# A change to a kernel

A Trainium2 kernel in Tile. Each change is traced through the code before it is run; then its result is given, and at the end why.

## The inputs

From the reference program:

~~~python
kernel_name = 'mk_conv_preact_d4_conv_nchw32_f53d75'
~~~

The reference program's inputs, by name, type and shape:

~~~text
x: float32 [8, 32, 256, 256]
L0_conv_w1: float32 [32, 32, 3, 3]
L0_conv_b1: float32 [32]
L0_conv_g1: float32 [32]
L0_conv_beta1: float32 [32]
L0_conv_w2: float32 [32, 32, 3, 3]
L0_conv_b2: float32 [32]
L0_conv_g2: float32 [32]
L0_conv_beta2: float32 [32]
L1_conv_t_grid: float32 [1, 256]
L1_conv_x_grid: float32 [1, 256]
L1_conv_wp1r: float32 [32, 32, 4]
L1_conv_wp1i: float32 [32, 32, 4]
L1_conv_wp2r: float32 [32, 32, 4]
L1_conv_wp2i: float32 [32, 32, 4]
L1_conv_wrr: float32 [32, 32, 4, 4]
L1_conv_wri: float32 [32, 32, 4, 4]
L2_conv_pn_g: float32 [32]
L2_conv_pn_b: float32 [32]
L2_conv_k1_ln_g: float32 [16]
L2_conv_k1_ln_b: float32 [16]
L2_conv_k1_ws: float32 [16, 128]
L2_conv_k1_wb: float32 [16, 16]
L2_conv_k1_bb: float32 [16]
L2_conv_k2_ln_g: float32 [16]
L2_conv_k2_ln_b: float32 [16]
L2_conv_k2_ws: float32 [16, 128]
L2_conv_k2_wb: float32 [16, 16]
L2_conv_k2_bb: float32 [16]
L2_conv_k3_ln_g: float32 [32]
L2_conv_k3_ln_b: float32 [32]
L2_conv_k3_ws: float32 [32, 256]
L2_conv_k3_wb: float32 [32, 32]
L2_conv_k3_bb: float32 [32]
L2_conv_k4_ln_g: float32 [32]
L2_conv_k4_ln_b: float32 [32]
L2_conv_k4_ws: float32 [32, 256]
L2_conv_k4_wb: float32 [32, 32]
L2_conv_k4_bb: float32 [32]
~~~

## The kernel

This version passes the check below. Parts that the changes do not touch are left out, as marked.

~~~python
import math
from contextlib import ExitStack
import numpy as np
import concourse.bass as bass
import concourse.tile as tile
from concourse import mybir
from concourse._compat import with_exitstack
F32 = mybir.dt.float32
AF = mybir.ActivationFunctionType
ALU = mybir.AluOpType
AX = mybir.AxisListType
PSUM = bass.MemoryType.PSUM
DRAM = bass.MemoryType.DRAM
P = 128
NB = 8
NC = 32
H = W = 256
RB = 64
NPIX = RB * W
FD = 512
M1 = M2 = 4
SUB = 128
NGRID = 8
GN_EPS = 1e-5
BN_EPS = 1e-5
LN_EPS = 1e-5
NORM_EPS = 1e-5
CLIP = float(np.float32(1.0 - 1e-5))
RADIUS = float(np.arctanh(np.float64(np.float32(1.0 - 1e-4))))
ROUND = 1.5 * 2.0**23
LOG_SET = "natural_log_exp_and_others"
class Ctx:
    def __init__(self, tc, ins, const, stat):
        self.tc = tc
        self.nc = tc.nc
        self.ins = ins
        self.const = const
        self.stat = stat
        self.kept = {}
    def keep(self, name, pool=None):
        if name not in self.kept:
            src = self.ins[name]
            t = (pool or self.const).tile(list(src.shape), F32, name=f"k_{name}", tag=f"k_{name}", bufs=1)
            self.nc.sync.dma_start(t[:], src)
            if pool is not None:
                return t
            self.kept[name] = t
        return self.kept[name]
    def fill(self, name, value):
        if name not in self.kept:
            t = self.const.tile([P, 1], F32, name=f"f_{name}", tag=f"f_{name}")
            self.nc.gpsimd.memset(t[:], value)
            self.kept[name] = t
        return self.kept[name]
# ... lines 55 to 62 stand in the diff
def combine_stats(cx, psum, mv, avg, eps, scale, bias):
    nc = cx.nc
    s = lambda tag: cx.stat.tile([P, 1], F32, name=tag, tag=f"cs_{tag}", bufs=2)
    pm = psum.tile([P, 2, FD], F32, name="pm", tag="q")
    nc.tensor.matmul(pm[:, 0, 0:1], avg[:], mv[:, 0:1], start=True, stop=True)
    d, q, m, v = s("d"), s("q"), s("m"), s("v")
    nc.vector.tensor_copy(m[:], pm[:, 0, 0:1])
    nc.vector.tensor_tensor(d[:], mv[:, 0:1], m[:], ALU.subtract)
    nc.vector.scalar_tensor_tensor(q[:], d[:], d[:], mv[:, 1:2], ALU.mult, ALU.add)
    nc.tensor.matmul(pm[:, 1, 0:1], avg[:], q[:], start=True, stop=True)
    nc.vector.tensor_copy(v[:], pm[:, 1, 0:1])
    rsqrt_col(cx, scale, v[:], eps, "c")
    nc.vector.scalar_tensor_tensor(bias, m[:], -1.0, scale, ALU.mult, ALU.mult)
def flat(ap):
    return ap.rearrange("p a b -> p (a b)")
def cut_factor(cx, work, psum, sq, n):
    nc = cx.nc
    ones = cx.keep("ones32")
    pq = psum.tile([P, 2, FD], F32, name="pq", tag="q")
    for t in range(n // FD):
        nc.tensor.matmul(pq[:, t, :], ones[:], sq[:, t * FD : (t + 1) * FD], start=True, stop=True)
    s = work.tile([P, 2 * FD], F32, name="cut", tag="cut")
    nc.vector.tensor_scalar(s[:, :n], flat(pq)[:, :n], 1.0 / RADIUS**2, 1.0, ALU.mult, ALU.max)
    nc.scalar.activation(s[:, :n], s[:, :n], AF.Ln)
    nc.scalar.activation(s[:, :n], s[:, :n], AF.Exp, scale=-0.5)
    return s
def conv_and_cut(cx, work, psum, pad, wconv, bias, out_dram, bn):
    nc = cx.nc
    HP = P // 2
    for g in range(16):
        acc = psum.tile([P, 2, FD], F32, name="acc", tag="acc")
        for tap in range(9):
            dy, dx = divmod(tap, 3)
            for i in range(2):
                rows = slice(i * HP, (i + 1) * HP)
                for t in range(2):
                    r = 4 * g + 2 * t + dy
                    nc.tensor.matmul(
                        acc[t * HP : (t + 1) * HP, i, :],
                        wconv[rows, tap, rows],
                        pad[rows, r : r + 2, dx : dx + W],
# ... lines 104 to 106 left out
        sq = work.tile([P, 2 * FD], F32, name="sq", tag="sq", bufs=4)
# ... lines 108 to 125 left out
def artanh_over(cx, work, psum, squares):
    nc = cx.nc
    gather = cx.keep("gather")
    q = psum.tile([P, 2, FD], F32, name="pn", tag="q")
    for t, sq in enumerate(squares):
# ... lines 131 to 134 left out
    ln, w, f, p, z = (nt(x) for x in ("ln", "w", "f", "p", "z"))
# ... lines 136 to 154 left out
def first_pass(cx, x, v1):
    nc = cx.nc
    bn = cx.stat.tile([P, NB * 32, 6], F32, name="bn", tag="bn")
    vec = cx.keep("vec0")
    spread, halo, g8 = cx.keep("spread"), cx.keep("halo"), cx.keep("avg_gn")
    nc.scalar.preload_act_table_set(LOG_SET)
    with (
        cx.tc.tile_pool(name="padA", bufs=2) as padp,
        cx.tc.tile_pool(name="workA", bufs=2) as work,
        cx.tc.tile_pool(name="psA", bufs=2, space=PSUM) as psum,
    ):
        wconv = cx.keep("cw1", padp)
        for b in range(NB):
# ... lines 168 to 177 left out
            gs = cx.stat.tile([P, 32, 6], F32, name="gs", tag="gs", bufs=2)
            for t in range(32):
                nc.vector.bn_stats(gs[:, t, :], pad[:, 1 + 2 * t : 3 + 2 * t, 1 : W + 1])
            mv = cx.stat.tile([P, 2], F32, name="mv", tag="mv", bufs=2)
# ... lines 182 to 184 left out
            sc, nb = sb[:, 0:1], sb[:, 1:2]
            edge = pad[:, 0 : RB + 2 : RB + 1, 1 : W + 1]
            sq = work.tile([P, 2 * FD], F32, name="sq", tag="sq", bufs=4)
# ... lines 188 to 199 left out
            for g in range(4):
                squares = []
                for i in range(4):
                    r = 1 + 16 * g + 4 * i
                    rows = pad[:, r : r + 4, 1 : W + 1]
                    sq = work.tile([P, 2 * FD], F32, name="sq", tag="sq", bufs=4)
# ... lines 206 to 211 left out
                for i in range(4):
                    r = 1 + 16 * g + 4 * i
                    rows = pad[:, r : r + 4, 1 : W + 1]
# ... lines 215 to 226 left out
def batch_norm(cx, bn, gamma, beta, tag):
    nc = cx.nc
    mv = cx.stat.tile([P, 2], F32, name="bmv", tag=f"bmv{tag}")
    nc.vector.bn_aggr(mv[:], bn[:])
    sb = cx.stat.tile([P, 2], F32, name="bsb", tag=f"bsb{tag}")
    with cx.tc.tile_pool(name=f"psBN{tag}", bufs=1, space=PSUM) as psum:
# ... lines 233 to 236 left out
def second_pass(cx, v1, sb, v2):
    nc = cx.nc
    bn = cx.stat.tile([P, NB * 32, 6], F32, name="bn", tag="bn")
    vec, halo = cx.keep("vec0"), cx.keep("halo")
    sc, tb = sb[:, 0:1], sb[:, 1:2]
    with (
        cx.tc.tile_pool(name="padB", bufs=2) as padp,
        cx.tc.tile_pool(name="workB", bufs=2) as work,
        cx.tc.tile_pool(name="psB", bufs=2, space=PSUM) as psum,
# ... lines 246 to 259 left out
                sq = work.tile([P, 2 * FD], F32, name="sq", tag="sq", bufs=4)
# ... lines 261 to 277 left out
def third_pass(cx, v2, sb, x, x1):
    nc = cx.nc
    norms = cx.stat.tile([P, NB, 2], F32, name="norm1", tag="norm1")
    gather, spread = cx.keep("gather"), cx.keep("spread")
    sc, tb = sb[:, 0:1], sb[:, 1:2]
    NT = 8
    CH = NT * FD
    with (
        cx.tc.tile_pool(name="workC", bufs=2) as work,
        cx.tc.tile_pool(name="psC", bufs=2, space=PSUM) as psum,
# ... lines 288 to 291 left out
                sq = work.tile([P, 2 * FD], F32, name="sq", tag="sq", bufs=4)
# ... lines 293 to 311 left out
            gs = cx.stat.tile([P, 32, 6], F32, name="gs", tag="gs", bufs=2)
# ... lines 313 to 315 left out
                xt = work.tile([P, CH], F32, name="xt", tag="xt")
# ... lines 317 to 338 left out
            mv = cx.stat.tile([P, 2], F32, name="mv", tag="mv", bufs=2)
# ... lines 340 to 345 left out
    class View:
        def tile(self, shape, dtype, name, tag):
            return pool.tile(shape, dtype, name=name, tag="f")
    return View()
def spread_norms(cx, norms):
# ... lines 351 to 353 left out
    with (
        cx.tc.tile_pool(name="spw", bufs=2) as work,
        cx.tc.tile_pool(name="spp", bufs=2, space=PSUM) as psum,
# ... lines 357 to 365 left out
def laplace_forward(cx, x1, norms, scratch):
    nc = cx.nc
    KP = NC * M1
    with (
        cx.tc.tile_pool(name="g", bufs=1) as gp,
        cx.tc.tile_pool(name="wl", bufs=2) as work,
    ):
# ... lines 373 to 377 left out
        with cx.tc.tile_pool(name="pg", bufs=2, space=PSUM) as psum:
            for axis, grid in ((0, "L1_conv_x_grid"), (1, "L1_conv_t_grid")):
# ... lines 380 to 385 left out
                BL = 2 * FD
# ... lines 387 to 424 left out
        acc = gp.tile([NB * M1, 2, NC, 2, M2], F32, name="racc", tag="racc")
        nc.vector.memset(acc[:], 0.0)
        with (
            cx.tc.tile_pool(name="pz", bufs=1, space=PSUM) as psz,
            cx.tc.tile_pool(name="pt", bufs=2, space=PSUM) as pst,
        ):
            for i in range(NC):
                xs = work.tile([P, NB, W], F32, name="xs", tag="xs")
# ... lines 433 to 452 left out
                half = NB // 2
# ... lines 454 to 479 left out
def laplace_inverse(cx, x1, scratch, x2):
    nc = cx.nc
    KP = NC * M1
    BL = 4
    with (
        cx.tc.tile_pool(name="c1", bufs=1) as cp,
        cx.tc.tile_pool(name="e", bufs=2) as ep,
        cx.tc.tile_pool(name="wi", bufs=2) as work,
        cx.tc.tile_pool(name="pu", bufs=3, space=PSUM) as psu,
        cx.tc.tile_pool(name="po", bufs=3, space=PSUM) as pso,
    ):
# ... lines 491 to 509 left out
        for axis, grid in ((0, "L1_conv_x_grid"), (1, "L1_conv_t_grid")):
            nc.sync.dma_start(zgrid[:, axis, :], cx.ins[grid].to_broadcast([P, W]))
        st = cp.tile([P, NB, NC, 6], F32, name="st2", tag="st2")
        for blk in range(NC // BL):
            for axis in range(2):
                t = lambda tag: ep.tile([P, BL, W], F32, name=tag, tag=f"e_{tag}")
                mag, turn, k, cs, sn = (t(n) for n in ("mag", "turn", "k", "cs", "sn"))
# ... lines 517 to 545 left out
            for j in range(BL):
                i = blk * BL + j
                xt = work.tile([P, NB, 2 * W], F32, name="xt", tag="xt")
                nc.sync.dma_start(xt[:], x1[:, i].rearrange("b (y t) w -> y b (t w)", t=2))
                for b in range(NB):
                    pu = psu.tile([P, 2, W], F32, name="pu", tag="pu")
# ... lines 552 to 570 left out
                    nc.vector.bn_stats(st[:, b, i, :], xt[:, b, :])
                nc.sync.dma_start(x2[:, i].rearrange("b (y t) w -> y b (t w)", t=2), xt[:])
        return row_norms(cx, cp, psu, st)
def row_norms(cx, pool, psum, st):
    nc = cx.nc
    avg, pick = cx.keep("avg_all", pool), cx.keep("pick")
    n = NB * NC
    t = lambda tag: pool.tile([P, NB, NC], F32, name=tag, tag=f"rn_{tag}")
    mean, dif, var, pm = t("mean"), t("dif"), t("var"), t("pm")
    f2 = lambda x: x.rearrange("p b c -> p (b c)")
    s6 = st.rearrange("p b c s -> p (b c) s")
    col = lambda k: s6[:, :, k]
    nc.vector.tensor_tensor(f2(mean), col(1), col(4), ALU.add)
    nc.vector.tensor_scalar(f2(mean), f2(mean), 0.5, None, ALU.mult)
    nc.vector.tensor_tensor(f2(dif), col(1), col(4), ALU.subtract)
# ... lines 586 to 589 left out
    def average(src, out):
        p = psum.tile([P, 2, W], F32, name="pu", tag="pu")
        nc.tensor.matmul(p[:, 0, :n], avg[:], f2(src), start=True, stop=True)
        nc.vector.tensor_copy(f2(pm), p[:, 0, :n])
        pair = pm.rearrange("p b (g s) -> p (b g) s", s=2)
# ... lines 595 to 599 left out
    average(mean, m)
    nc.vector.tensor_tensor(f2(dif), f2(mean), f2(m), ALU.subtract)
    nc.vector.tensor_tensor(f2(dif), f2(dif), f2(dif), ALU.mult)
    nc.vector.tensor_tensor(f2(var), f2(var), f2(dif), ALU.add)
    average(var, v)
    rs, nb = t("rs"), t("nb")
    rsqrt_col(cx, f2(rs), f2(v), GN_EPS, "r")
    nc.vector.scalar_tensor_tensor(f2(nb), f2(m), -1.0, f2(rs), ALU.mult, ALU.mult)
    out = cx.stat.tile([P, NB, 2], F32, name="norm2", tag="norm2")
    for k, src in enumerate((rs, nb)):
# ... lines 610 to 812 stand in the diff
    n = R * W
    with cx.tc.tile_pool(name="wp", bufs=2) as work:
        for b in range(NB):
            rows = x3[b].rearrange("p (r w) -> p r w", w=W)
            dst = out[b].rearrange("c (rb r) w -> rb c (r w)", rb=4)
            for k in range(RB // R):
                raw = work.tile([P, R + 2, W], F32, name="raw", tag="raw")
                lo, hi = k * R - 1, k * R + R + 1
                if k == 0:
                    nc.gpsimd.memset(raw[0:32, 0, :], 0.0)
                    nc.sync.dma_start(raw[32:128, 0, :], rows[0:96, RB - 1, :])
                if hi > RB:
                    nc.gpsimd.memset(raw[96:128, R + 1, :], 0.0)
                    nc.sync.dma_start(raw[0:96, R + 1, :], rows[32:128, 0, :])
                a, z = max(lo, 0), min(hi, RB)
                nc.sync.dma_start(raw[:, a - lo : z - lo, :], rows[:, a:z, :])
# ... lines 829 to 831 left out
                nc.vector.tensor_scalar(
                    v[:, :, 1 : W + 1], raw[:], norms[:, b, 0:1], norms[:, b, 1:2], ALU.mult, ALU.add
# ... lines 834 to 838 left out
                acc = work.tile([P, R, W], F32, name="acc", tag="acc")
                first = True
                for dy, dx, near, far in ((1, 1, 128, 1), (1, 0, 64, 2), (1, -1, 32, 4), (0, 1, 16, 8)):
                    s = work.tile([P, R + 1, W + 2], F32, name="s", tag="s", bufs=3)
                    r0 = 0 if dy else 1
                    c0, c1 = (0, W + 1) if dx == 1 else (1, W + 1) if dx == 0 else (1, W + 2)
                    d = s[:, r0 : R + 1, c0:c1]
                    nc.gpsimd.tensor_tensor(
                        d, v[:, r0 + dy : R + 1 + dy, c0 + dx : c1 + dx], v[:, r0 : R + 1, c0:c1], ALU.subtract
                    )
                    nc.scalar.activation(d, d, AF.Sigmoid, scale=10.0)
                    here = s[:, 1 : R + 1, 1 : W + 1]
                    there = s[:, 1 - dy : R + 1 - dy, 1 - dx : W + 1 - dx]
                    t = acc if first else work.tile([P, R, W], F32, name="t", tag="t")
                    nc.vector.scalar_tensor_tensor(
                        t[:], here, float(near) / far, there, ALU.mult, ALU.subtract
                    )
                    if not first:
                        nc.vector.scalar_tensor_tensor(acc[:], t[:], float(far), acc[:], ALU.mult, ALU.add)
                    first = False
                fa = acc.rearrange("p r w -> p (r w)")
                nc.vector.tensor_scalar(fa, fa, 15.0, 1.0 / 255.0, ALU.add, ALU.mult)
                nc.vector.tensor_tensor(acc[:], acc[:], raw[:, 1 : R + 1, :], ALU.add)
                nc.sync.dma_start(dst[:, :, k * n : (k + 1) * n], fa)
@with_exitstack
def layers(ctx: ExitStack, tc: tile.TileContext, ins, out):
    const = ctx.enter_context(tc.tile_pool(name="const", bufs=1))
    stat = ctx.enter_context(tc.tile_pool(name="stat", bufs=1))
    dram = ctx.enter_context(tc.tile_pool(name="dram", bufs=1, space=DRAM))
    cx = Ctx(tc, ins, const, stat)
    image = lambda name, shape: [dram.tile(shape, F32, name=f"{name}{b}", tag=f"{name}{b}") for b in range(NB)]
    whole = lambda name: dram.tile([NB, NC, H, W], F32, name=name, tag=name)
    vec = cx.keep("vec0")
    v1, v2 = image("v1_", [P, NPIX]), image("v2_", [P, NPIX])
    bn = first_pass(cx, ins["x"], v1)
    sb = batch_norm(cx, bn, vec[:, 1:2], vec[:, 2:3], 1)
    bn = second_pass(cx, v1, sb, v2)
    sb = batch_norm(cx, bn, vec[:, 4:5], vec[:, 5:6], 2)
    x1 = whole("x1")
    norms = third_pass(cx, v2, sb, ins["x"], x1)
    tc.strict_bb_all_engine_barrier()
    scratch = dram.tile([2, NB * M1, NC * M2], F32, name="res1", tag="res1")
    x2 = whole("x2")
    laplace_forward(cx, x1, spread_norms(cx, norms), scratch)
    norms = laplace_inverse(cx, x1, scratch, x2)
# ... lines 884 to 890 stand in the diff
    p = np.arange(P)
    f = np.float32
# ... lines 893 to 902 stand in the diff
    out["quarter"] = np.full((P, P), 0.25, f)
    out["pick"] = (ch[:, None] == np.arange(32)[None, :]).astype(f)
    gather = np.zeros((P, 8, 32), f)
    for t in range(8):
        gather[p, t, 4 * t + p // 32] = 1.0
    out["gather"] = gather
    out["spread"] = np.ascontiguousarray(gather.transpose(2, 1, 0))
    halo = np.ones((P, 2), f)
    halo[:32, 0] = 0.0
    halo[96:, 1] = 0.0
    out["halo"] = halo
    turn = 2.0 * np.pi * np.outer(np.arange(SUB), np.arange(SUB)) / SUB
    out["dft_cos"] = np.cos(turn).astype(f)
    out["dft_sin"] = np.sin(turn).astype(f)
    out["dft_nsin"] = -out["dft_sin"]
    out["dft_freq"] = (2.0 * np.pi * np.fft.fftfreq(SUB)).astype(f)[:, None]
    out["mask_k"] = (p[:, None] // M1 == np.arange(NC)[None, :]).astype(f)
    return out
def _block_diagonal(blocks, where):
    out = np.zeros((P, blocks.shape[0], P), np.float32)
    for rows, cols in where:
        out[np.ix_(rows, range(blocks.shape[0]), cols)] = blocks.transpose(1, 0, 2)
    return out
def _laid_out(a):
    out = {"x": a["x"]}
    blocks = [np.arange(32) + 32 * rb for rb in range(4)]
    for k in (1, 2):
        taps = a[f"L0_conv_w{k}"].transpose(2, 3, 1, 0).reshape(9, NC, NC)
        out[f"cw{k}"] = _block_diagonal(taps, [(r, r) for r in blocks])
    names = [f"L0_conv_{n}{k}" for k in (1, 2) for n in ("b", "g", "beta")]
    out["vec0"] = np.tile(np.stack([a[n] for n in names], axis=1), (4, 1))
    for n in ("L1_conv_t_grid", "L1_conv_x_grid"):
        out[n] = a[n]
    poles = [f"L1_conv_wp{k}{c}" for k in (1, 2) for c in "ri"]
    for n in poles:
        out[n] = a[n]
    out["poles"] = np.stack([a[n].transpose(0, 2, 1).reshape(P, NC) for n in poles], axis=1)
    re, im = (a[f"L1_conv_wr{c}"].transpose(2, 0, 1, 3) for c in "ri")
    both = np.stack([np.stack([re, im], axis=3), np.stack([im, re], axis=3)], axis=2)
# ... lines 942 to 949 stand in the diff
    for k, (feat, block) in feature.items():
        ws, wb = a[f"L2_conv_k{k}_ws"], a[f"L2_conv_k{k}_wb"]
        o, i = wb.shape
        mats = np.concatenate([ws.reshape(o, i, NGRID).transpose(2, 1, 0), wb.T[None]], axis=0)
        where = []
        for blk in range(P // i):
            rows = np.flatnonzero(block == blk)
            where.append(rows[np.argsort(feat[rows])])
# ... lines 958 to 964 stand in the diff
    from concourse.bass_utils import run_bass_kernel_spmd
    arrays = {k: np.ascontiguousarray(v) for k, v in _laid_out({k: np.asarray(v) for k, v in inputs.items()}).items()}
    arrays.update(_constants())
    nc = bacc.Bacc("TRN2", target_bir_lowering=False, num_devices=1)
    ins = {k: nc.dram_tensor(f"in_{k}", v.shape, F32, kind="ExternalInput").ap() for k, v in arrays.items()}
    out = nc.dram_tensor("out_0", (NB, NC, H, W), F32, kind="ExternalOutput").ap()
    with tile.TileContext(nc) as tc:
        layers(tc, ins, out)
    r = run_bass_kernel_spmd(nc, [{f"in_{k}": v for k, v in arrays.items()}], core_ids=[0])
    return r.results[0]["out_0"]
~~~

## The check

Each version is built for the chip and then run in the instruction-level simulator with its race detector on. The run must end, and the outputs must be finite and agree with the reference within bounds. A version can fail by a data race, a semaphore race, a deadlock, NaN or inf, wrong values, a read of memory that it has not written, or a refusal by the build. The simulator fills memory that was never written with NaN and refuses most reads of bytes that still belong to an earlier tile. Tile gives a tile its slot at its first write; tiles of one tag take their slots in the order in which the code first writes them, while other ready work may be reordered; a deadlock over slots is found when the kernel is built. The race detector takes semaphore waits and drains, with what follows from them, as order. Queue order serves between TensorE's matmuls and transposes, except in the row-tile case below; on another engine it does not order a compute instruction's write after an earlier compute instruction's read, whatever the distance. It also counts as data races, when nothing orders them, two engines on one PSUM bank and 32-partition quadrant, reads included; two matmuls from different row tiles of one tiling mode into one bank and quadrant; and two Pool instructions in which different Q7 cores both read or both write the same 16 partitions, the cores being counted from each operand's start partition. A wait on an engine's compute instruction covers its earlier compute instructions. Most reads of SBUF or PSUM bytes last written under another tensor's name are refused, padding included.

## Change 1, to the kernel above

~~~diff
--- before.py
+++ after.py
@@ -55,8 +55,8 @@
 def rsqrt_col(cx, out, var, eps, tag):
     nc = cx.nc
     n = out.shape[-1]
-    ve = cx.stat.tile([P, n], F32, name="ve", tag=f"ve_{tag}", bufs=2)
-    half = cx.stat.tile([P, n], F32, name="half", tag=f"half_{tag}", bufs=2)
+    ve = cx.stat.tile([P, n], F32, name="ve", tag=f"ve_{tag}", bufs=1)
+    half = cx.stat.tile([P, n], F32, name="half", tag=f"half_{tag}", bufs=1)
     nc.vector.tensor_scalar(ve[:], var, eps, None, ALU.add)
     nc.gpsimd.memset(half[:], -0.5)
     nc.gpsimd.tensor_tensor(out, ve[:], half[:], ALU.pow)
@@ -610,203 +610,403 @@
         nc.vector.tensor_tensor(pm[:], src[:], pick[:].unsqueeze(1).to_broadcast([P, NB, NC]), ALU.mult)
         nc.vector.tensor_reduce(out[:, :, k], pm[:], AX.X, ALU.add)
     return out
-def layer_norm(cx, work, psum, src, center, mean):
-    nc = cx.nc
-    n = 2 * FD
-    pc = psum.tile([P, 2, FD], F32, name="pc", tag="q")
-    for t in range(2):
-        nc.tensor.matmul(pc[:, t, :], center[:], src[:, t * FD : (t + 1) * FD], start=True, stop=True)
-    sq = work.tile([P, n], F32, name="lsq", tag="lsq")
-    nc.scalar.activation(sq[:], flat(pc), AF.Square)
-    pv = psum.tile([P, 2, FD], F32, name="pv", tag="q")
-    for t in range(2):
-        nc.tensor.matmul(pv[:, t, :], mean[:], sq[:, t * FD : (t + 1) * FD], start=True, stop=True)
-    rs = work.tile([P, n], F32, name="lrs", tag="lrs")
-    nc.scalar.activation(rs[:], flat(pv), AF.Ln, bias=cx.fill("ln_eps", LN_EPS)[:])
-    nc.scalar.activation(rs[:], rs[:], AF.Exp, scale=-0.5)
-    out = work.tile([P, n], F32, name="lout", tag="lout")
-    nc.vector.tensor_tensor(out[:], flat(pc), rs[:], ALU.mult)
-    return out
+CHAINS = ((-3.5, 3), (-0.5, 3), (2.5, 2))
+BIG = 1e30
+UN = 4 * FD
+def interleave(a, b):
+    na, nb = len(a), len(b)
+    i = j = 0
+    while i < na or j < nb:
+        if j >= nb or (i < na and i * nb <= j * na):
+            a[i]()
+            i += 1
+        else:
+            b[j]()
+            j += 1
+def pipeline(jobs):
+    back = []
+    for job in jobs:
+        front, after = job()
+        interleave(back, front)
+        back = after
+    interleave(back, [])
 class Kan:
-    def __init__(self, cx, k, pool, center, mean):
+    def __init__(self, cx, k, pool, center, size, spread):
         nc = cx.nc
+        self.size, self.spread = size, spread
+        self.center = center
         self.w = cx.keep(f"kw{k}", pool)
         vec = cx.keep(f"kv{k}", pool)
         self.bias = vec[:, 2:3]
-        self.aff = pool.tile([P, 2], F32, name="aff", tag=f"aff{k}")
-        nc.vector.tensor_scalar(self.aff[:], vec[:, 0:2], 1.75, None, ALU.mult)
-        self.center, self.mean = center, mean
-def fast_kan(cx, work, psum, src, kan):
-    nc = cx.nc
-    n = 2 * FD
-    acc = psum.tile([P, 2, FD], F32, name="acc", tag="acc")
-    def add(k, rhs):
-        for t in range(2):
-            nc.tensor.matmul(
-                acc[:, t, :],
-                kan.w[:, k, :],
-                rhs[:, t * FD : (t + 1) * FD],
-                start=k == NGRID,
-                stop=k == NGRID - 1,
-            )
-    ln = layer_norm(cx, work, psum, src, kan.center, kan.mean)
-    sg = work.tile([P, n], F32, name="sg", tag="sg")
-    nc.vector.tensor_scalar(sg[:], src[:], -40.0, None, ALU.max)
-    nc.scalar.activation(sg[:], sg[:], AF.Exp, scale=-1.0)
-    nc.scalar.activation(sg[:], sg[:], AF.Ln, bias=1.0)
-    nc.scalar.activation(sg[:], sg[:], AF.Exp, scale=-1.0)
-    nc.gpsimd.tensor_tensor(sg[:], sg[:], src[:], ALU.mult)
-    add(NGRID, sg)
-    nc.vector.tensor_scalar(ln[:], ln[:], kan.aff[:, 0:1], kan.aff[:, 1:2], ALU.mult, ALU.add)
-    u2 = work.tile([P, n], F32, name="u2", tag="u2")
-    nc.gpsimd.tensor_tensor(u2[:], ln[:], ln[:], ALU.mult)
-    for j in range(NGRID):
-        c = j - 3.5
-        bs = work.tile([P, n], F32, name="bs", tag="bs", bufs=4)
-        nc.vector.scalar_tensor_tensor(bs[:], ln[:], 2.0 * c, u2[:], ALU.mult, ALU.subtract)
-        nc.scalar.activation(bs[:], bs[:], AF.Exp, bias=cx.fill(f"c2_{abs(c)}", -c * c)[:])
-        add(j, bs)
-    return acc
-def mixing(cx, x2, norms, x3, ydr, adr, ddr):
+        self.off = pool.tile([P, len(CHAINS) + 1], F32, name="off", tag=f"off{k}")
+        for d, (c, _) in enumerate(CHAINS):
+            nc.vector.tensor_scalar(self.off[:, d : d + 1], vec[:, 1:2], 1.75, -c, ALU.mult, ALU.add)
+        nc.vector.tensor_scalar(self.off[:, -1:], vec[:, 1:2], 3.5, None, ALU.mult)
+        self.centerg = pool.tile([P, P], F32, name="cg", tag=f"cg{k}")
+        nc.sync.dma_start(self.centerg[:], cx.ins[f"kg{k}"].to_broadcast([P, P]))
+        nc.vector.scalar_tensor_tensor(self.centerg[:], self.centerg[:], 1.75, center[:], ALU.mult, ALU.mult)
+        for c, m in CHAINS:
+            for e in range(1, m):
+                j = int(c + 3.5) + e
+                nc.vector.tensor_scalar(
+                    self.w[:, j, :], self.w[:, j, :], math.exp(-2 * e * c - e * e), None, ALU.mult
+                )
+class Mixer:
+    def __init__(self, cx, work, psum, cp):
+        self.cx, self.work, self.psum = cx, work, psum
+        self.gather = {n: cx.keep(f"gather{n}", cp) for n in (16, 32)}
+        self.spread = {n: cx.keep(f"spread{n}", cp) for n in (16, 32, "c")}
+        self.eps = cx.fill("ln_eps", LN_EPS)
+    def rstd(self, steps, src, center, size, spread, bias, then):
+        nc, work, psum = self.cx.nc, self.work, self.psum
+        gather, spread = self.gather[size], self.spread[spread]
+        sq = work.tile([P, UN], F32, name="lsq", tag="lsq", bufs=1)
+        rs = work.tile([P, P], F32, name="lrs", tag="lrs", bufs=2)
+        def centre(q):
+            cols = slice(q * FD, (q + 1) * FD)
+            pc = psum.tile([P, FD], F32, name="pc", tag="q", bufs=2)
+            nc.tensor.matmul(pc[:], center, src[:, cols], start=True, stop=True)
+            nc.scalar.activation(sq[:, cols], pc[:], AF.Square, bias=bias)
+        def narrow():
+            pn = psum.tile([P, FD], F32, name="pn", tag="q", bufs=2)
+            for m in range(4):
+                for j in range(4):
+                    nc.tensor.matmul(
+                        pn[32 * j : 32 * j + 32, :P],
+                        gather[:, m, :],
+                        sq[:, j * FD + m * P : j * FD + (m + 1) * P],
+                        start=m == 0,
+                        stop=m == 3,
+                    )
+            nc.scalar.activation(rs[:], pn[:, :P], AF.Ln, bias=self.eps[:])
+            nc.scalar.activation(rs[:], rs[:], AF.Exp, scale=-0.5)
+        def widen(q):
+            rows = slice(32 * q, 32 * q + 32)
+            pr = psum.tile([P, FD], F32, name="pr", tag="q", bufs=2)
+            for m in range(4):
+                nc.tensor.matmul(
+                    pr[:, m * P : (m + 1) * P], spread[rows, m, :], rs[rows, :], start=True, stop=True
+                )
+            then(q, pr)
+        for q in range(4):
+            steps.append(lambda q=q: centre(q))
+        steps.append(narrow)
+        for q in range(4):
+            steps.append(lambda q=q: widen(q))
+    def front(self, kan, get):
+        nc, work, psum = self.cx.nc, self.work, self.psum
+        steps = []
+        src = get
+        xs = work.tile([P, UN], F32, name="xs", tag="lsq", bufs=1)
+        es = [work.tile([P, UN], F32, name="e", tag="e", bufs=5) for _ in range(len(CHAINS) + 1)]
+        def scaled(q, pr):
+            cols = slice(q * FD, (q + 1) * FD)
+            nc.vector.tensor_tensor(xs[:, cols], src[:, cols], pr[:], ALU.mult)
+        self.rstd(steps, src, kan.center[:], kan.size, kan.spread, 0.0, scaled)
+        pu = {}
+        def recentre(h):
+            pu[h] = psum.tile([P, 2, FD], F32, name="pu", tag="u", bufs=1)
+            for t in range(2):
+                q = 2 * h + t
+                nc.tensor.matmul(
+                    pu[h][:, t, :], kan.centerg[:], xs[:, q * FD : (q + 1) * FD], start=True, stop=True
+                )
+        def square(h, d):
+            out = es[d][:, h * 2 * FD : (h + 1) * 2 * FD]
+            if d < len(CHAINS):
+                nc.scalar.activation(out, flat(pu[h]), AF.Square, bias=kan.off[:, d : d + 1])
+            else:
+                nc.scalar.activation(out, flat(pu[h]), AF.Exp, bias=kan.off[:, d : d + 1], scale=2.0)
+        for h in range(2):
+            steps.append(lambda h=h: recentre(h))
+            for d in range(len(CHAINS) + 1):
+                steps.append(lambda h=h, d=d: square(h, d))
+        return steps, es
+    def back(self, kan, es, silu, extra=(), whole=None):
+        nc, work, psum = self.cx.nc, self.work, self.psum
+        steps = []
+        acc = []
+        count = [0]
+        total = NGRID + 1 + len(extra)
+        def add(w, rhs, full=False):
+            if not acc:
+                acc.extend(psum.tile([P, FD], F32, name="acc", tag="acc", bufs=4) for _ in range(4))
+            for a in range(4):
+                for c in range(4):
+                    i, j = (a, c) if full else (c, a)
+                    out = slice(32 * i, 32 * i + 32)
+                    rows = slice(None) if full else out
+                    nc.tensor.matmul(
+                        acc[i][32 * j : 32 * j + 32, :],
+                        w[rows, out],
+                        rhs[rows, j * FD : (j + 1) * FD] if rhs.shape[-1] == UN else rhs[rows, :],
+                        start=count[0] == 0,
+                        stop=count[0] == total - 1,
+                    )
+            count[0] += 1
+        def first(d):
+            nc.scalar.activation(es[d][:], es[d][:], AF.Exp, scale=-1.0)
+        last = {}
+        def follow(d, e):
+            n = work.tile([P, UN], F32, name="en", tag="en", bufs=3)
+            prev = es[d] if e == 1 else last[d]
+            nc.vector.scalar_tensor_tensor(n[:], es[-1][:], BIG, prev[:], ALU.min, ALU.mult)
+            last[d] = n
+            add(kan.w[:, int(CHAINS[d][0] + 3.5) + e, :], n[:])
+        def basis(d):
+            first(d)
+            add(kan.w[:, int(CHAINS[d][0] + 3.5), :], es[d][:])
+        steps.append(lambda: basis(0))
+        if whole is None:
+            steps.append(lambda: add(kan.w[:, NGRID, :], silu[:]))
+        else:
+            steps.append(lambda: add(whole[:], silu[:], True))
+        steps.append(lambda: follow(0, 1))
+        steps.append(lambda: basis(1))
+        steps.append(lambda: follow(0, 2))
+        for w, rhs in extra:
+            steps.append(lambda w=w, rhs=rhs: add(w, rhs))
+        steps.append(lambda: follow(1, 1))
+        steps.append(lambda: basis(2))
+        steps.append(lambda: follow(1, 2))
+        steps.append(lambda: follow(2, 1))
+        return steps, acc
+    def silu(self, steps, src, out):
+        nc = self.cx.nc
+        steps.append(lambda: nc.vector.tensor_scalar(out[:], src[:], -40.0, None, ALU.max))
+        steps.append(lambda: nc.scalar.activation(out[:], out[:], AF.Exp, scale=-1.0))
+        steps.append(lambda: nc.scalar.activation(out[:], out[:], AF.Ln, bias=1.0))
+        steps.append(lambda: nc.scalar.activation(out[:], out[:], AF.Exp, scale=-1.0))
+        steps.append(lambda: nc.vector.tensor_tensor(out[:], out[:], src[:], ALU.mult))
+def mixing(cx, x2, norms, x3, ydr, sdr, adr, ddr):
     nc = cx.nc
     out_norms = cx.stat.tile([P, NB, 2], F32, name="norm3", tag="norm3")
-    n = 2 * FD
-    LD = 2 * n
     nc.scalar.preload_act_table_set(LOG_SET)
     with (
         cx.tc.tile_pool(name="cm", bufs=1) as cp,
         cx.tc.tile_pool(name="io", bufs=2) as io,
         cx.tc.tile_pool(name="wm", bufs=2) as work,
-        cx.tc.tile_pool(name="pm", bufs=2, space=PSUM) as psum,
+        cx.tc.tile_pool(name="pm", bufs=1, space=PSUM) as psum,
     ):
-        center = {k: cx.keep(f"center_{k}", cp) for k in ("a", "b", "c")}
-        mean = {k: cx.keep(f"mean_{k}", cp) for k in ("a", "b", "c")}
+        center = {n: cx.keep(f"center_{n}", cp) for n in (16, 32, "c")}
         kans = {
-            k: Kan(cx, k, cp, center[lay], mean[lay])
-            for k, lay in ((1, "b"), (2, "c"), (3, "a"), (4, "a"))
+            k: Kan(cx, k, cp, center[c], n, c)
+            for k, n, c in ((1, 16, 16), (2, 16, "c"), (3, 32, 32), (4, 32, 32))
         }
+        silu_c = cx.keep("kws2", cp)
         ident = cx.keep("ident", cp)
-        pn = cx.keep("pn", cp)
-        one_more = cp.tile([P, NB, 2], F32, name="res2", tag="res2")
-        nc.vector.tensor_scalar(one_more[:, :, 0], norms[:, :, 0], 1.0, None, ALU.add)
-        nc.vector.tensor_scalar(one_more[:, :, 1], norms[:, :, 1], kans[4].bias, None, ALU.add)
+        ones = cp.tile([P, 1], F32, name="ones", tag="ones")
+        nc.vector.memset(ones[:], 1.0)
+        pn_b = cx.keep("pn_b", cp)
+        pn_g = cp.tile([P, P], F32, name="png", tag="png")
+        nc.sync.dma_start(pn_g[:], cx.ins["pn_g"].to_broadcast([P, P]))
+        nc.vector.tensor_tensor(pn_g[:], pn_g[:], center[32][:], ALU.mult)
+        vecs = cp.tile([P, 4, NB], F32, name="vecs", tag="vecs")
+        nc.vector.tensor_scalar(vecs[:, 0, :], norms[:, :, 0], 1.0, None, ALU.add)
+        nc.vector.tensor_scalar(vecs[:, 1, :], norms[:, :, 1], kans[4].bias, None, ALU.add)
+        nc.vector.reciprocal(vecs[:, 2, :], norms[:, :, 0])
+        nc.vector.tensor_tensor(vecs[:, 2, :], vecs[:, 2, :], norms[:, :, 1], ALU.mult)
+        pb = psum.tile([P, FD], F32, name="pb", tag="q", bufs=2)
+        nb = cp.tile([P, NB], F32, name="nb", tag="nb")
+        nc.vector.tensor_copy(nb[:], norms[:, :, 1])
+        nc.tensor.matmul(pb[:, :NB], center[32][:], nb[:], start=True, stop=True)
+        nc.vector.tensor_copy(vecs[:, 3, :], pb[:, :NB])
+        mixer = Mixer(cx, work, psum, cp)
         def by_row(dr, rb, k):
             at = (rb * 8 + k) * W
             return dr[:, :, at : at + W].rearrange("h c w -> c h w")
-        def image_norm(b):
+        def load_rows(dr, k, tag, bufs):
+            t = io.tile([P, UN], F32, name=tag, tag=tag, bufs=bufs)
+            for rb in range(4):
+                nc.sync.dma_start(
+                    t[rb * 32 : rb * 32 + 32].rearrange("c (h w) -> c h w", w=W), by_row(dr, rb, k)
+                )
+            return t
+        scaled = {}
+        def image_norm(b, k):
+            if k == 0:
+                scaled[b] = tuple(work.tile([P, P], F32, name=n, tag=n) for n in ("cs", "cgs"))
+                for t, src in zip(scaled[b], (center[32], pn_g)):
+                    nc.vector.tensor_scalar(t[:], src[:], norms[:, b, 0:1], None, ALU.mult)
+            cs, cgs = scaled[b]
             xin = x2[b].rearrange("c (rb r) w -> rb c (r w)", rb=4)
-            for k in range(NPIX // LD):
-                xt = io.tile([P, LD], F32, name="xt", tag="xt")
-                nc.sync.dma_start(xt[:], xin[:, :, k * LD : (k + 1) * LD])
+            xt = io.tile([P, UN], F32, name="xt", tag="xt")
+            nc.sync.dma_start(xt[:], xin[:, :, k * UN : (k + 1) * UN])
+            xs = work.tile([P, UN], F32, name="xs", tag="lsq", bufs=1)
+            y = io.tile([P, UN], F32, name="yt", tag="yt")
+            sg = io.tile([P, UN], F32, name="st", tag="st")
+            front, back = [], []
+            def scale(q, pr):
+                cols = slice(q * FD, (q + 1) * FD)
+                nc.vector.scalar_tensor_tensor(
+                    xs[:, cols], xt[:, cols], vecs[:, 2, b : b + 1], pr[:], ALU.add, ALU.mult
+                )
+            def normed(h):
+                pu = psum.tile([P, 2, FD], F32, name="pu", tag="u", bufs=1)
+                for t in range(2):
+                    q = 2 * h + t
+                    nc.tensor.matmul(pu[:, t, :], cgs[:], xs[:, q * FD : (q + 1) * FD], start=True, stop=True)
                 nc.vector.tensor_scalar(
-                    xt[:], xt[:], norms[:, b, 0:1], norms[:, b, 1:2], ALU.mult, ALU.add
-                )
-                for h in range(2):
-                    part = xt[:, h * n : (h + 1) * n]
-                    y = layer_norm(cx, work, psum, part, center["a"], mean["a"])
-                    nc.vector.tensor_scalar(part, y[:], pn[:, 0:1], pn[:, 1:2], ALU.mult, ALU.add)
+                    y[:, h * 2 * FD : (h + 1) * 2 * FD], flat(pu), pn_b[:, 0:1], None, ALU.add
+                )
+            def store(dr, t):
                 for rb in range(4):
                     nc.sync.dma_start(
-                        by_row(ydr[b], rb, k),
-                        xt[rb * 32 : rb * 32 + 32].rearrange("c (h w) -> c h w", w=W),
-                    )
-        def down_columns(b):
-            for hf in range(2):
-                for k in range(32 * W // LD):
-                    at = (slice(None), slice(hf * 16, hf * 16 + 16), slice(k * LD, (k + 1) * LD))
-                    yt = io.tile([P, LD], F32, name="yt", tag="yt")
-                    nc.sync.dma_start(yt[:], ydr[b][at])
-                    at_out = io.tile([P, LD], F32, name="ot", tag="ot")
-                    for h in range(2):
-                        acc = fast_kan(cx, work, psum, yt[:, h * n : (h + 1) * n], kans[1])
+                        by_row(dr, rb, k), t[rb * 32 : rb * 32 + 32].rearrange("c (h w) -> c h w", w=W)
+                    )
+            mixer.rstd(front, xt, cs[:], 32, 32, vecs[:, 3, b : b + 1], scale)
+            front += [lambda: normed(0), lambda: normed(1)]
+            back.append(lambda: store(ydr[b], y))
+            mixer.silu(back, y, sg)
+            back.append(lambda: store(sdr[b], sg))
+            return front, back
+        def down_columns(b, hf, k):
+            at = lambda dr: dr[b][:, hf * 16 : hf * 16 + 16, k * UN : (k + 1) * UN].rearrange("h c q -> c h q")
+            y = io.tile([P, UN], F32, name="yt", tag="yt")
+            sg = io.tile([P, UN], F32, name="st", tag="st")
+            nc.sync.dma_start(y[:], at(ydr))
+            nc.sync.dma_start(sg[:], at(sdr))
+            front, es = mixer.front(kans[1], y)
+            back, acc = mixer.back(kans[1], es, sg)
+            out = io.tile([P, UN], F32, name="at", tag="at")
+            def finish():
+                for i in range(4):
+                    nc.vector.tensor_scalar(
+                        out[:, i * FD : (i + 1) * FD], acc[i][:], kans[1].bias, None, ALU.add
+                    )
+                for j in range(4):
+                    c0 = hf * 16
+                    dst = adr[b][:, c0 : c0 + 16, k * UN + j * FD : k * UN + (j + 1) * FD]
+                    dst = dst.rearrange("h (i c) q -> i c h q", c=4)
+                    for i in range(4):
+                        nc.sync.dma_start(dst[i], out[32 * j : 32 * j + 32, i * FD : (i + 1) * FD])
+            back.append(finish)
+            return front, back
+        def along_rows(b, k):
+            n = UN // 2
+            tiles = []
+            for dr, tag in ((ydr, "yt"), (sdr, "st")):
+                t = io.tile([P, UN // P, 2, 64], F32, name=tag, tag=tag)
+                src = dr[b].rearrange("h (c s) q -> s c h q", s=2)
+                for s in range(2):
+                    nc.sync.dma_start(
+                        t[:, :, s, :], src[s][:, :, k * n : (k + 1) * n].rearrange("c h (k w) -> c h k w", w=64)
+                    )
+                tiles.append(t)
+            turned = [
+                io.tile([P, UN], F32, name="yc", tag="dt", bufs=1),
+                work.tile([P, UN], F32, name="sc", tag="sg", bufs=1),
+            ]
+            front, back = [], []
+            def turn(t, out, q, copy):
+                px = psum.tile([P, FD], F32, name="px", tag="q", bufs=2)
+                for blk in range(4):
+                    nc.tensor.transpose(
+                        px[:, blk * P : (blk + 1) * P],
+                        t[:, 4 * q + blk].rearrange("p s c -> p (s c)"),
+                        ident[:],
+                    )
+                copy(out[:, q * FD : (q + 1) * FD], px[:])
+            for q in range(4):
+                front.append(lambda q=q: turn(tiles[0], turned[0], q, nc.vector.tensor_copy))
+            more, es = mixer.front(kans[2], turned[0])
+            front += more
+            for q in range(4):
+                front.append(lambda q=q: turn(tiles[1], turned[1], q, nc.scalar.copy))
+            back, acc = mixer.back(kans[2], es, turned[1], whole=silu_c)
+            dc = work.tile([P, UN], F32, name="dc", tag="lsq", bufs=1)
+            ot = io.tile([P, 2, n], F32, name="at", tag="at")
+            def bias():
+                for i in range(4):
+                    nc.vector.tensor_scalar(
+                        dc[:, i * FD : (i + 1) * FD], acc[i][:], kans[2].bias, None, ALU.add
+                    )
+            def turn_back(blk):
+                pd = psum.tile([P, 4, 4, 32], F32, name="pd", tag="q", bufs=2)
+                for i in range(4):
+                    lo = i * FD + blk * P
+                    nc.tensor.transpose(pd[:, :, i, :], dc[:, lo : lo + P], ident[:])
+                src = pd.rearrange("p j i (w s c) -> p s j (i w) c", s=2, c=8)
+                dst = ot.rearrange("p s (j k w c) -> p s k j w c", j=4, k=4, c=8)
+                for s in range(2):
+                    nc.vector.tensor_copy(dst[:, s, blk], src[:, s])
+            def store():
+                dst = ddr[b].rearrange("h (c s) q -> s c h q", s=2)
+                for s in range(2):
+                    nc.sync.dma_start(dst[s][:, :, k * n : (k + 1) * n], ot[:, s, :])
+            back.append(bias)
+            for blk in range(4):
+                back.append(lambda blk=blk: turn_back(blk))
+            back.append(store)
+            return front, back
+        def together(b, k, held):
+            cols = slice(k * UN, (k + 1) * UN)
+            def third():
+                y, sg = load_rows(ydr[b], k, "yt", 2), load_rows(sdr[b], k, "st", 2)
+                at, dt = load_rows(adr[b], k, "at", 2), load_rows(ddr[b], k, "dt", 1)
+                front, es = mixer.front(kans[3], y)
+                back, acc = mixer.back(kans[3], es, sg, [(ident[:], at[:]), (ident[:], dt[:])])
+                def finish():
+                    for i in range(4):
                         nc.vector.tensor_scalar(
-                            at_out[:, h * n : (h + 1) * n], flat(acc), kans[1].bias, None, ALU.add
+                            at[:, i * FD : (i + 1) * FD], acc[i][:], kans[3].bias, None, ALU.add
                         )
-                    nc.sync.dma_start(adr[b][at], at_out[:])
-        def along_rows(b):
-            ysrc = ydr[b].rearrange("h (c s) q -> s c h q", s=2)
-            dout = ddr[b].rearrange("h (c s) q -> s c h q", s=2)
-            for k in range(32 * W // n):
-                yt = io.tile([P, 2, n], F32, name="yt", tag="yt")
-                ot = io.tile([P, 2, n], F32, name="ot", tag="ot")
-                for s in range(2):
-                    nc.sync.dma_start(yt[:, s, :], ysrc[s][:, :, k * n : (k + 1) * n])
-                for h in range(2):
-                    yb = work.tile([P, 8, 2, 64], F32, name="yb", tag="yb")
-                    for s in range(2):
-                        nc.gpsimd.tensor_copy(
-                            yb[:, :, s, :],
-                            yt[:, s, h * FD : (h + 1) * FD].rearrange("p (k w) -> p k w", w=64),
+                back.append(finish)
+                held["z"] = at
+                return front, back
+            def fourth():
+                z = held["z"]
+                if k == 0:
+                    diag[b] = work.tile([P, P], F32, name="diag", tag="diag")
+                    nc.vector.tensor_scalar(diag[b][:], ident[:], vecs[:, 1, b : b + 1], None, ALU.mult)
+                    gs[b] = cx.stat.tile([P, 32, 6], F32, name="gs", tag="gs", bufs=2)
+                xt = io.tile([P, UN], F32, name="xt", tag="xt")
+                nc.sync.dma_start(xt[:], x2[b].rearrange("c (rb r) w -> rb c (r w)", rb=4)[:, :, cols])
+                sg = work.tile([P, UN], F32, name="sg", tag="sg", bufs=1)
+                steps = []
+                mixer.silu(steps, z, sg)
+                front, es = mixer.front(kans[4], z)
+                back, acc = mixer.back(kans[4], es, sg, [(diag[b], ones[:].to_broadcast([P, FD]))])
+                front = front[:4] + steps[:1] + front[4:9] + steps[1:] + front[9:]
+                def finish():
+                    for i in range(4):
+                        c = slice(i * FD, (i + 1) * FD)
+                        nc.vector.scalar_tensor_tensor(
+                            xt[:, c], xt[:, c], vecs[:, 0, b : b + 1], acc[i][:], ALU.mult, ALU.add
                         )
-                    px = psum.tile([P, 2, FD], F32, name="px", tag="q")
-                    for blk in range(8):
-                        nc.tensor.transpose(
-                            flat(px)[:, blk * P : (blk + 1) * P],
-                            yb[:, blk].rearrange("p s w -> p (s w)"),
-                            ident[:],
+                        nc.vector.bn_stats(gs[b][:, 4 * k + i, :], xt[:, c])
+                    nc.sync.dma_start(x3[b][:, cols], xt[:])
+                    if k == NPIX // UN - 1:
+                        mv = cx.stat.tile([P, 2], F32, name="mv", tag="mv", bufs=2)
+                        nc.vector.bn_aggr(mv[:], gs[b][:])
+                        combine_stats(
+                            cx, View(psum), mv, cx.keep("avg_gn"), GN_EPS, out_norms[:, b, 0:1], out_norms[:, b, 1:2]
                         )
-                    xc = work.tile([P, n], F32, name="xc", tag="xc")
-                    nc.vector.tensor_copy(xc[:], flat(px))
-                    acc = fast_kan(cx, work, psum, xc, kans[2])
-                    dc = work.tile([P, n], F32, name="dc", tag="dc")
-                    nc.vector.tensor_scalar(dc[:], flat(acc), kans[2].bias, None, ALU.add)
-                    pd = psum.tile([P, 2, FD], F32, name="pd", tag="q")
-                    for blk in range(8):
-                        nc.tensor.transpose(
-                            flat(pd)[:, blk * P : (blk + 1) * P], dc[:, blk * P : (blk + 1) * P], ident[:]
-                        )
-                    blocks = flat(pd).rearrange("p (k s w) -> p s k w", s=2, w=64)
-                    for s in range(2):
-                        nc.vector.tensor_copy(
-                            ot[:, s, h * FD : (h + 1) * FD].rearrange("p (k w) -> p k w", w=64),
-                            blocks[:, s],
-                        )
-                for s in range(2):
-                    nc.sync.dma_start(dout[s][:, :, k * n : (k + 1) * n], ot[:, s, :])
-        def together(b):
-            xin = x2[b].rearrange("c (rb r) w -> rb c (r w)", rb=4)
-            gs = cx.stat.tile([P, 32, 6], F32, name="gs", tag="gs", bufs=2)
-            for k in range(NPIX // LD):
-                cols = slice(k * LD, (k + 1) * LD)
-                xt = io.tile([P, LD], F32, name="xt", tag="xt")
-                nc.sync.dma_start(xt[:], xin[:, :, cols])
-                tiles = []
-                for dr, tag in ((ydr, "yt"), (adr, "at"), (ddr, "dt")):
-                    t = io.tile([P, LD], F32, name=tag, tag=tag)
-                    for rb in range(4):
-                        nc.sync.dma_start(
-                            t[rb * 32 : rb * 32 + 32].rearrange("c (h w) -> c h w", w=W),
-                            by_row(dr[b], rb, k),
-                        )
-                    tiles.append(t)
-                yt, at, dt = tiles
-                nc.gpsimd.tensor_tensor(at[:], at[:], dt[:], ALU.add)
-                nc.vector.tensor_scalar(
-                    xt[:], xt[:], one_more[:, b, 0:1], one_more[:, b, 1:2], ALU.mult, ALU.add
-                )
-                for h in range(2):
-                    half = slice(h * n, (h + 1) * n)
-                    acc = fast_kan(cx, work, psum, yt[:, half], kans[3])
-                    z = at[:, half]
-                    nc.vector.scalar_tensor_tensor(z, flat(acc), kans[3].bias, z, ALU.add, ALU.add)
-                    acc = fast_kan(cx, work, psum, z, kans[4])
-                    nc.vector.tensor_tensor(xt[:, half], flat(acc), xt[:, half], ALU.add)
-                for t in range(LD // FD):
-                    nc.vector.bn_stats(gs[:, k * (LD // FD) + t, :], xt[:, t * FD : (t + 1) * FD])
-                nc.sync.dma_start(x3[b][:, cols], xt[:])
-            mv = cx.stat.tile([P, 2], F32, name="mv", tag="mv", bufs=2)
-            nc.vector.bn_aggr(mv[:], gs[:])
-            combine_stats(
-                cx, psum, mv, cx.keep("avg_gn"), GN_EPS, out_norms[:, b, 0:1], out_norms[:, b, 1:2]
-            )
-        image_norm(0)
+                back.append(finish)
+                return front, back
+            return third, fourth
+        gs, diag = {}, {}
+        norm = lambda b: [lambda k=k: image_norm(b, k) for k in range(NPIX // UN)] if b < NB else []
+        def maps12(b):
+            jobs = [lambda hf=hf, k=k: down_columns(b, hf, k) for hf in range(2) for k in range(4)]
+            return jobs + [lambda k=k: along_rows(b, k) for k in range(8)]
+        def maps34(b):
+            pairs = [together(b, k, {}) for k in range(NPIX // UN)]
+            jobs = [pairs[0][0]]
+            for k in range(1, len(pairs)):
+                jobs += [pairs[k][0], pairs[k - 1][1]]
+            return jobs + [pairs[-1][1]]
+        jobs = norm(0) + norm(1)
         for b in range(NB):
-            if b + 1 < NB:
-                image_norm(b + 1)
-            down_columns(b)
-            along_rows(b)
-            together(b)
+            jobs += maps12(b) + norm(b + 2) + maps34(b)
+        with cx.tc.manual_schedule():
+            pipeline(jobs)
     return out_norms
+class View:
+    def __init__(self, pool):
+        self.pool = pool
+    def tile(self, shape, dtype, name, tag):
+        return self.pool.tile(shape, dtype, name=name, tag="u", bufs=1)
 def binary_pattern(cx, x3, norms, out):
     nc = cx.nc
     R = 8
@@ -884,7 +1084,7 @@
     tc.strict_bb_all_engine_barrier()
     x3 = image("x3_", [P, NPIX])
     rows = [8, NC, 32 * W]
-    norms = mixing(cx, x2, norms, x3, image("y_", rows), image("a_", rows), image("d_", rows))
+    norms = mixing(cx, x2, norms, x3, *(image(n, rows) for n in ("y_", "s_", "a_", "d_")))
     tc.strict_bb_all_engine_barrier()
     binary_pattern(cx, x3, norms, out)
 def _constants():
@@ -893,10 +1093,16 @@
     same = lambda key: (key[:, None] == key[None, :]).astype(f)
     ch = p % 32
     out = {"ident": np.eye(P, dtype=f), "ones32": same(p // 32)}
-    for name, key, size in (("a", p // 32, 32), ("b", p % 16 // 2, 16), ("c", p % 64 // 8, 16)):
-        mean = same(key) / f(size)
-        out[f"mean_{name}"] = mean
-        out[f"center_{name}"] = np.eye(P, dtype=f) - mean
+    for size in (16, 32):
+        out[f"center_{size}"] = np.eye(P, dtype=f) - same(p // size) / f(size)
+        to = np.zeros((P, 4, 32), f)
+        for m in range(4):
+            to[p, m, 8 * m + p // size] = 1.0
+        out[f"gather{size}"] = to / f(size)
+        out[f"spread{size}"] = np.tile(to.transpose(2, 1, 0), (4, 1, 1))
+    turned = p // 8 % 8 * 16 + p // 64 * 8 + p % 8
+    out["center_c"] = out["center_16"][turned]
+    out["spreadc"] = np.ascontiguousarray(out["spread16"][:, :, turned])
     out["avg_gn"] = same(ch // 2) / f(8)
     out["avg_bn"] = same(ch) / f(4)
     out["avg_all"] = np.full((P, P), 1.0 / P, f)
@@ -942,8 +1148,8 @@
     out["res"] = np.tile(both.reshape(M1, NC, 2, NC * 2 * M2), (NB, 1, 1, 1))
     p = np.arange(P)
     feature = {
-        1: (p // 16 * 2 + p % 2, p % 16 // 2),
-        2: (p % 8 * 2 + p // 64, p % 64 // 8),
+        1: (p % 8 * 2 + p // 8 % 2, p // 16),
+        2: (p % 8 * 2 + p // 8 % 2, p // 16),
         3: (p % 32, p // 32),
         4: (p % 32, p // 32),
     }
@@ -958,7 +1164,11 @@
         out[f"kw{k}"] = _block_diagonal(mats, [(r, r) for r in where])
         vec = np.stack([a[f"L2_conv_k{k}_{n}"] for n in ("ln_g", "ln_b", "bb")], axis=1)
         out[f"kv{k}"] = vec[feat]
-    out["pn"] = np.tile(np.stack([a["L2_conv_pn_g"], a["L2_conv_pn_b"]], axis=1), (4, 1))
+        if k == 2:
+            out["kws2"] = out["kw2"][p // 8 % 8 * 16 + p // 64 * 8 + p % 8, NGRID]
+        out[f"kg{k}"] = np.ascontiguousarray(vec[feat, 0][None])
+    out["pn_g"] = np.tile(a["L2_conv_pn_g"], 4)[None]
+    out["pn_b"] = np.tile(a["L2_conv_pn_b"], 4)[:, None]
     return out
 def kernel(**inputs):
     import concourse.bacc as bacc
~~~

### Trace

1. Hunks in order.
- `rsqrt_col`: tags `ve_*` and `half_*` go from two slots to one.
- Mixing block: `layer_norm`, `fast_kan` and the old `mixing` go. `interleave`, `pipeline`, `Mixer` and `View` come, with a rewritten `Kan` and a new `mixing`. PSUM tags become `q` (2 slots of one bank), `u` (1 of two) and `acc` (4 of one). SBUF tags of the `UN`-sized tiles are `lsq` 1, `e` 5, `en` 3, `sg` 1, `dt` 1, and `xt`, `yt`, `st`, `at` 2 each.
- `layers`: a fourth DRAM image set, `s_`.
- Constants and layout: `center_16/32/c`, `gather*`, `spread*`, `kws2`, `kg*`, `pn_g`, `pn_b`, new feature orders for maps 1 and 2.

2. `rsqrt_col` with one slot: each call writes `ve` and `half`, and the pow on gpsimd reads both. The next call's writes need that pow only, which precedes them. No later work of the same call needs a second slot. That closes it.

3. PSUM space: `q` 2 banks, `u` 2, `acc` 4, eight in all. `View` maps the `[P, 2, FD]` tile of `combine_stats` onto `u`, so it fits.

4. Row tiles in `add`. With `full` false, `i, j = (c, a)`: row tile 32i writes `acc[i][32 * j : 32 * j + 32, :]`, so row tile 0 owns the bank of `acc[0]` and row tile 3 that of `acc[3]`. Two row tiles never share a bank. With `full` true the matmul spans all 128 rows, another tiling mode, in TensorE order. In `widen`, the four matmuls of one `pr` share a row tile, and the next `q` takes another tile. `start` is true on the first `add` only, per quadrant, which agrees with the Trainium skill's PSUM page: clearing goes by bank and quadrant. No fault.

5. Block swap. `acc[i]` partition 32j+m holds input block i, columns of block j. In `down_columns`, `out[32 * j : 32 * j + 32, i * FD : ...]` goes to `dst[i]` at column block j, which undoes the swap. In `third`, `at` becomes swapped. `fourth` swaps back, so `xt[:, c]` with `acc[i]` matches. The biases depend on p%16 or p%32 only, so moving 32-blocks keeps them right. The `diag` rows depend on the channel, if the group norm is equal over row blocks, as its per-channel purpose requires.

6. DRAM order. `third` for k=0 is called before the back of `along_rows` k=7 when `norm(b + 2)` is empty. Does it read unwritten `ddr`? It reads q from (rb·8+0)·256: 0, 2048, 4096 and 6144, each 256 long. `along_rows` k=7 stores q 7168..8191. The last one read is k=6's, whose back ran beside the front of k=7. Disjoint, closed.

7. `dt`, one slot. `jobs = [pairs[0][0]]` is followed by `pairs[1][0]`, so `third` k=1 issues its `dt` load before the back of k=0 reads the old `dt`. The load is the last of that job on the sync queue, and the reader on TensorE needs only y, st and at data loaded earlier. A wait, not a cycle, if the engines keep their own orders.

8. `e`, five slots, four tiles per job. For two `down_columns` jobs the front has 9+10=19 steps and the back 9+1=10. New `es[3]` is written at front 13, when back steps 0..6 are out. Three slots are free by then and all three are taken, so it needs the Vector read of `follow(2, 1)` at back 8, emitted at j=16. That Vector instruction reads `es` and takes an `en` slot whose matmul came earlier. TensorE stops at `recentre(1)` (front 14), but the Vector work does not wait on it. No cycle per engine.

9. `lsq`, one slot, is shared by `lsq`, `xs` and also `dc = work.tile([P, UN], F32, name="dc", tag="lsq", bufs=1)`. The first two follow one another within a front: `narrow` is the last reader of `sq`, and `scaled` then writes `xs`. But `dc` is written in the back of `along_rows`, beside the next job's front. Where does it fall relative to that front's `xs`?

Front of the next `along_rows`: turns 0..3, centre 4..7, narrow 8, widen 9..12 (write `xs`), `recentre(0)` 13, squares 14..17, `recentre(1)` 18, squares 19..22, turns 23..26. That is 27 steps. Back: basis, silu and follow steps 0..8, `bias` 9, `turn_back` 10..13, store 14. That is 15 steps.

The rule is `i * nb <= j * na`. For `bias`, 9·27=243 needs j·15≥243, so j=17. For `turn_back(0)`, 270 needs j=18, where 18·15=270, and the back goes first on a tie. The order is therefore front 16, `bias`, front 17, `turn_back(0)`, front 18.

`bias` makes the first write of `dc` and needs the only `lsq` slot. `xs` is still to be read by `recentre(1)`, which takes its columns 1024..2047. On TensorE, `turn_back(0)` with `nc.tensor.transpose(pd[:, :, i, :], dc[...], ident[:])` stands ahead of `recentre(1)`. So `dc` waits for `xs` to be released, `xs` waits for `recentre(1)`, and that waits behind transposes which need `dc`. A cycle.

10. Does it recur or dissolve elsewhere? `along_rows` k=7 before `third`, front 19: `bias` at 9·19=171, j=12; `turn_back(0)` at 190, j=13; `recentre(1)` is step 14. The same cycle. Before `image_norm`, front 11: `bias` at 99, j=7; `turn_back(0)` at 110, j=8, while the last `widen` is step 8 and `normed` 9 and 10. The same again. Every job after an `along_rows` meets it.

Could the order be changed? Ordinary scheduling might lift the ready `recentre(1)` over the blocked transposes. But `with cx.tc.manual_schedule():` encloses `pipeline(jobs)`, and by its name it keeps the written order. Its body is not printed, which leaves some doubt. The Trainium skill states that matmuls run in program order, so the chip itself does not lift one.

11. Other one-slot tags. `sg`: fourth k=7 follows fourth k=6; the back reads the old `sg` in step 1, emitted at j=3, and the new write is front 4. `along_rows` writes `sc` at front 23. Closed. `acc` is read in `finish` or `bias`, before the next back begins. Closed.

12. Weighing. Values, PSUM layout and DRAM order hold on the printed lines. The one strong fault is the single `lsq` slot, needed by `dc` while `xs` still has a reader behind `dc`'s own readers on TensorE. It is met at the second `along_rows` of the first image and is found while building. The forecast is a deadlock; the remaining doubt is whether the manual schedule really holds the written order.

Verdict before the run: it deadlocks (chance of passing: 36 in 100).

### Result

The version deadlocked.

~~~text
DeadlockException: Deadlock detected!
Tile dc_31323 (needed by I-31886, InstTensorScalarPtr from kernel.py::921) is waiting for a slot of tag 'lsq' of pool 'wm' (bufs=1); all of that tag's slots are held by xs_31631.
If the tiles on a line above must be live at the same time, raise bufs= for their tag or give some of them another tag.
  line 1181, in kernel: with tile.TileContext(nc) as tc:
~~~

## Trying a fix

Step 9 found it: `dc_31323` is the first `along_rows` job's `dc`, I-31886 at line 921 is the `tensor_scalar` of `bias`, `xs_31631` the next front's `xs`; line 1181 only opens the context. `dc` needs a slot outside `lsq`; idle `xt` adds no space.

~~~diff
--- before.py
+++ after.py
@@ -915,5 +915,5 @@
                 front.append(lambda q=q: turn(tiles[1], turned[1], q, nc.scalar.copy))
             back, acc = mixer.back(kans[2], es, turned[1], whole=silu_c)
-            dc = work.tile([P, UN], F32, name="dc", tag="lsq", bufs=1)
+            dc = io.tile([P, UN], F32, name="dc", tag="xt")
             ot = io.tile([P, 2, n], F32, name="at", tag="at")
             def bias():
~~~

`bias` no longer waits for `xs`. `along_rows` loads no `xt`; beside a following `image_norm`, one `xt` and one `dc` fill the two slots, and both are released before the next load. Shapes match, `bias` writes all 2048 columns, and the space total is unchanged. The `e`, `u` and `dt` orders recount without a cycle. A second fault in values or in a job not yet reached remains the main risk. Chance of passing: 83 in 100.

The patched version was refused by the build.

~~~text
ValueError: Unable to balance aps with more than 3 dims for APs yt_31308 and y_0_27902 with shapes [128, 16, 1, 64] and [16, 8, 16, 64]; aps [[2048, 128], [128, 16], [1, 1], [1, 64]] and [[16384, 16], [262144, 8], [64, 16], [1, 64]]
  Generated at kernel.py:892
  line 1181, in kernel: with tile.TileContext(nc) as tc:
~~~

### A second try, on top of the first

The first fault is gone: no deadlock is reported, and a fault it hid now shows. Line 892 is the `yt` load of `along_rows`; line 1181 only closes the context. The destination `t[:, :, s, :]` has 128 partitions, 16 blocks and 64 columns. The DRAM side must step c by 16384 and h by 262144, which do not merge, then blocks by 64 and columns by 1: four dims, and three is the limit. The old load had c, h and one run of 1024. The change's block-wise tile set it off, for `yt` and `st` alike. One DMA per channel removes c, leaving 8, 16 and 64 on both sides; partitions 8c to 8c+7 keep the layout that `turn` reads. The store through `ot[:, s, :]` still has three dims.

~~~diff
--- before.py
+++ after.py
@@ -890,7 +890,9 @@
                 src = dr[b].rearrange("h (c s) q -> s c h q", s=2)
                 for s in range(2):
-                    nc.sync.dma_start(
-                        t[:, :, s, :], src[s][:, :, k * n : (k + 1) * n].rearrange("c h (k w) -> c h k w", w=64)
-                    )
+                    for c in range(NC // 2):
+                        nc.sync.dma_start(
+                            t[8 * c : 8 * c + 8, :, s, :],
+                            src[s][c][:, k * n : (k + 1) * n].rearrange("h (k w) -> h k w", w=64),
+                        )
                 tiles.append(t)
             turned = [
~~~

Both sides now have three dims of 8, 16 and 64, and 16 channels times two parities fill all 128 partitions. Each job issues 64 loads where it issued four, on the same queue and before its own steps, so slots and their order stay as they were. Space is unchanged. Remaining risks are a later build limit and values, since nothing past the build has been run. Chance of passing: 77 in 100.

The patched version passed the check.

The passing run bears out both causes: the release order of the `lsq` slot and the count of DMA dims. It was made in the simulator, not on a chip. The patch cures both faults for the check. It gives up one `xt` slot while `dc` lives, so a second `image_norm` load may wait, and it splits four loads into 64. The first hunk was run without the second and met the DMA refusal; the second was not run without the first. One count in the second try is wrong as worded: 16 values of c times eight of h fill the 128 partitions, and the two parities fill the axis s.

## Why change 1 failed

The deciding rule comes from the first message: a tile waits until a slot of its tag is released. The written order under `manual_schedule` was not escaped, so a back tile may not need a slot whose last reader stands behind the back tile's own readers on TensorE. The earlier kernel gave `dc` its own tag `dc` in a two-slot pool, without `manual_schedule`.

The second rule comes from the next message: the two sides of one DMA must balance within three dims. A partition axis that spans two DRAM axes which do not merge already costs two of them, which leaves one dim for the rest. The earlier kernel kept to that: it loaded whole runs into `yt[:, s, :]` and made the block order afterwards, with `nc.gpsimd.tensor_copy` into `yb`. The change moved that reordering into the load. The first stop had hidden this one.

On a chip. The build stops while the instructions are being ordered, so no program exists and nothing reaches a chip.

The trace in hindsight. The forecast was right. Step 9 decided it, and its order recounts: 243 gives j=17, 270 gives j=18. Step 10's other cases also recount (12 and 13; 7 and 8), but were not run separately. It rested on the unprinted body of `manual_schedule`; the result settles that doubt: no reordering lifted `recentre(1)`. Steps 7 and 8 hold: the patched version keeps the early `dt` load and the five `e` slots, and it passes. Step 12 is false in calling the `lsq` slot the one strong fault: the block-wise load in `along_rows` was a second, which no step counted.

To carry over. When a software pipeline under a manual schedule interleaves one job's back with the next job's front, list every tile of each shared tag by first write and last read in the interleaved order. Where all slots of a tag are held by tiles that still have reads to come, the first write of a back tile waits. It deadlocks if the release it waits for depends, on one engine or through a chain over several, on work that stands behind the back tile's own write or readers; otherwise it is only a wait. When a reordering moves from an engine copy into a DMA, count the dims of both sides after splitting the partition axis.
